# A change to a kernel

A Trainium2 kernel in Tile for eight cores. Each change is traced through the code before it is run; then its result is given, and at the end why.

## The kernel

This version passes the check below. Lines that stand in the diff are not repeated here, as marked.

~~~python
# ... lines 1 to 3 stand in the diff
from concourse import bass, mybir
from concourse.libnrt import PhysicalAddress, logical_to_physical_core_id
from concourse.kernels.custom_comms.operand import get_peer_info
F32 = mybir.dt.float32
BF = mybir.dt.bfloat16
ALU = mybir.AluOpType
ACTF = mybir.ActivationFunctionType
AX = mybir.AxisListType
ET = mybir.EngineType
P = 128
SHIFT = 30.0
GROUPS = [list(range(8))]
def input_shard_spec():
    return {
        "x": (("core_a", "core_b"), "hbm", None),
        "ctx_768": (("core_a", "core_b"), "hbm", None),
    }
def _rope_tables():
    inv_freq = 1.0 / 10000.0 ** (np.arange(0, 32, 2, dtype=np.float32) / 32)
# ... lines 23 to 29 stand in the diff
    return get_peer_info(arm.pa, PhysicalAddress.from_phys(phys, node_id=arm.node_id_4))
def kernel(tc, ins, outs):
    nc = tc.nc
    out = outs[0]
    pid = nc.sync.partition_id()
    half = pid % 2
# ... lines 36 to 87 stand in the diff
        nc.sync.dma_start(w1o_sb[:], ins["L1_xattn_wout"].rearrange("(k p) n -> p k n", p=P))
# ... lines 89 to 109 stand in the diff
            return t[g][:, KN:KN + VN].rearrange("p (k h d) -> p k h d", k=4, d=65)
        def v1_ap(t):
            return t[:, K1N:K1N + V1N].rearrange("p (k h d) -> p k h d", k=4, d=33)
# ... lines 113 to 122 stand in the diff
        xh = sb.tile([P, 4, 512], BF, name="xh", tag="xh")
        for b in range(2):
            for n in (2 * b, 2 * b + 1):
                nc.vector.bn_stats(st[:, n, :], x_sb[:, n, :])
                nc.vector.bn_aggr(mv[:, n, :], st[:, n, :])
            sl = slice(2 * b, 2 * b + 2)
            nc.vector.tensor_scalar(rstd[:, sl], mv[:, sl, 1], 1e-5, None, ALU.add)
            nc.gpsimd.tensor_tensor(rstd[:, sl], rstd[:, sl], mhalf[:, 0:2], ALU.pow)
            for n in (2 * b, 2 * b + 1):
# ... lines 132 to 191 stand in the diff
            nc.vector.scalar_tensor_tensor(x1[:, q, :], ps[:], 0.125, x1[:, q, :], ALU.mult, ALU.add)
            nc.vector.bn_stats(rst[:, q, :], x1[:, q, :])
            nc.vector.bn_aggr(rmv[:, q, :], rst[:, q, :])
            nc.vector.scalar_tensor_tensor(rr[:, q:q + 1], rmv[:, q, 0:1], rmv[:, q, 0:1], rmv[:, q, 1:2],
                                           ALU.mult, ALU.add)
            nc.vector.tensor_scalar(rr[:, q:q + 1], rr[:, q:q + 1], 1e-5, None, ALU.add)
# ... lines 198 to 204 stand in the diff
                                        xn[:, 2 * b + n, k * P:(k + 1) * P], ident[:])
            nc.vector.tensor_copy(xnT[:, :, b * 256:(b + 1) * 256], ps[:].rearrange("p (k c) -> p k c", k=4))
        def rope_norm(ps, tab, writes, qscale):
            raw = wk2.tile([P, 512], BF, name="raw", tag="raw")
            t1 = wk2.tile([P, 512], BF, name="t1", tag="t1")
            t2 = wk2.tile([P, 512], BF, name="t2", tag="t2")
# ... lines 211 to 217 stand in the diff
            nsb = tab[:, 2, :].unsqueeze(1).broadcast_to([P, 16, 16])
            psb = tab[:, 3, :].unsqueeze(1).broadcast_to([P, 16, 16])
            nc.vector.tensor_tensor(t1[:].rearrange("p (h d) -> p h d", d=32),
                                    raw[:].rearrange("p (h d) -> p h d", d=32), cosb, ALU.mult)
            nc.vector.tensor_tensor(o4[:, :, 0, :], r4[:, :, 1, :], nsb, ALU.mult)
            nc.vector.tensor_tensor(o4[:, :, 1, :], r4[:, :, 0, :], psb, ALU.mult)
            nc.vector.tensor_tensor(t1[:], t1[:], t2[:], ALU.add)
            nc.vector.tensor_tensor(t2[:], t1[:], t1[:], ALU.mult)
            nc.vector.tensor_reduce(ss[:], t2[:].rearrange("p (h d) -> p h d", d=32), AX.X, ALU.add)
            nc.vector.tensor_scalar(ss[:], ss[:], 1e-24, qscale, ALU.max, ALU.mult)
# ... lines 228 to 259 stand in the diff
            def wr(t1, rnb):
                for par in range(2):
                    nc.vector.tensor_tensor(
                        q1t[:, q, par, :].rearrange("p (h a d) -> p h a d", a=2, d=32)[:, :, par, :],
# ... lines 264 to 300 stand in the diff
                cc.wait_inc(cc.sems[0], inc, acquire=[ev[:]])
            nc.sync.dma_start(o5[:, q, :, :].rearrange("r p d -> p r d"), ev[:])
        def pair_send(pieces, name):
            with tc.collective(replica_groups=GROUPS, shared_outs=[d[:] for d, _ in pieces],
                               sems=len(pieces), stream=name) as cc:
                for arm in tc.SwitchCoreId([ET.Pool], n=128):
                    pr = _peer(arm, (arm.logical % 8) ^ 1)
                    for (d, s), sem in zip(pieces, cc.sems):
                        cc.remote_dma(d[:], s[:], remote_sem=sem, pid=pr.peer_pid, routing_id=pr.peer_routing_id,
                                      dma_engine_mask=pr.peer_dma_mask)
                        cc.wait_inc(sem, bin(pr.peer_dma_mask).count("1"), acquire=[d[:]])
        chunks = []
        for p in range(8):
            for kp in range(2):
                chunks.append(("A", 0, p, kp))
        for p in range(8):
            for kp in range(2, 4):
                chunks.append(("B", 0, p, kp))
# ... lines 319 to 328 stand in the diff
            return (KVo, kt) if kt < 4 else (KVr, kt - 4)
        def S(i):
            kind, b, u, kk = chunks[i]
            s = psS.tile([P, 2, 512], F32, name="S", tag="S")
            if kind != "D":
                for j in range(2):
                    T, kt = src0(2 * kk + j)
                    for h in range(2):
                        r = slice(64 * h, 64 * h + 64)
                        nc.tensor.matmul(s[:, h, j * 256:(j + 1) * 256],
                                         lhsT=kt_ap(T, u // 4, u % 4)[r, kt * P:(kt + 1) * P],
                                         rhs=QT[r, u, b * 256:(b + 1) * 256], start=True, stop=True,
                                         skip_group_check=True)
            else:
# ... lines 343 to 350 stand in the diff
            pt = pP.tile([P, 2, 512], BF, name="Pt", tag="Pt")
            nc.scalar.activation(pt[:], st_S.pop(i)[:], ACTF.Exp, bias=(0.0 if kind == "D" else -SHIFT))
            st_P[i] = pt
        def A(i):
            kind, b, u, kk = chunks[i]
            pt = st_P.pop(i)
            if kind != "D":
                first, last = kk == (2 if kind == "B" else 0), kk == (1 if kind == "A" else 3)
                if first:
                    acc[0] = psA.tile([P, 512], F32, name="acc", tag="acc")
                a = acc[0]
                for j in range(2):
                    T, kt = src0(2 * kk + j)
                    for h in range(2):
                        for q in range(2):
                            o = (h * 2 + q) * 65
                            nc.tensor.matmul(a[:, o:o + 65],
                                             lhsT=pt[:, h, j * 256 + q * P:j * 256 + (q + 1) * P],
                                             rhs=v_ap(T, u // 4)[:, kt, 2 * (u % 4) + h, :],
                                             start=(first and j == 0 and h == 0 and q == 0),
                                             stop=(last and j == 1), skip_group_check=True)
                if last:
                    if kind == "A":
                        nc.vector.tensor_copy(part[:, u, :], a[:, 0:260])
                        return
                    tot = wk2.tile([P, 260], F32, name="tot", tag="tot")
                    if kind == "B":
                        nc.vector.tensor_tensor(tot[:], a[:, 0:260], part[:, u, :], ALU.add)
                    else:
                        nc.vector.tensor_copy(tot[:], a[:, 0:260])
                    tv = tot[:].rearrange("p (h q d) -> p h q d", h=2, d=65)
                    dsl = D0[:, 2 * u:2 * u + 2, 2 * b:2 * b + 2]
                    rc = wk2.tile([P, 2, 2], F32, name="rc", tag="rc")
                    nc.vector.tensor_copy(dsl, tv[:, :, :, 64])
                    nc.vector.reciprocal(rc[:], dsl)
                    nc.vector.tensor_tensor(
                        O[:, 2 * b:2 * b + 2, u * P:(u + 1) * P].rearrange("p q (h d) -> p h q d", h=2),
                        tv[:, :, :, 0:64], rc[:].unsqueeze(3).broadcast_to([P, 2, 2, 64]), ALU.mult)
            else:
                if kk == 0:
# ... lines 391 to 494 stand in the diff
~~~

## The check

Each version is built for the chip and then run in the instruction-level simulator with its race detector on. The run must end, and the outputs must be finite and agree with the reference within bounds. A version can fail by a data race, a semaphore race, a deadlock, NaN or inf, wrong values, a read of memory that it has not written, or a refusal by the build. The simulator fills memory that was never written with NaN and refuses most reads of bytes that still belong to an earlier tile. Tile gives a tile its slot at its first write; tiles of one tag take their slots in the order in which the code first writes them, while other ready work may be reordered; a deadlock over slots is found when the kernel is built.

## Change 1, to the kernel above

~~~diff
--- before.py
+++ after.py
@@ -1,3 +1,4 @@
+import ml_dtypes
 import numpy as np
 from collections import deque
 from contextlib import ExitStack
@@ -23,7 +24,7 @@
     t = np.arange(1024, dtype=np.float32)
     fr = np.einsum("i,j->ij", t, inv_freq).astype(np.float32)
     c, s = np.cos(fr), np.sin(fr)
-    return np.ascontiguousarray(np.concatenate([c, c, -s, s], axis=-1).astype(np.float32))
+    return np.ascontiguousarray(np.concatenate([c, c, -s, s], axis=-1).astype(ml_dtypes.bfloat16))
 def _peer(arm, rank):
     base = arm.logical - arm.logical % 8
     phys = logical_to_physical_core_id(base + rank, arm.node_id_4)
@@ -36,52 +37,52 @@
     x_d = ins["x"].rearrange("a t d -> (a t) d")
     ctx_d = ins["ctx_768"].rearrange("a t d -> (a t) d")
     rope = nc.inline_tensor(_rope_tables(), name="rope_tab")
-    ident_d = nc.inline_tensor(np.eye(128, dtype=np.float32), name="ident_tab")
+    ident_d = nc.inline_tensor(np.eye(128).astype(ml_dtypes.bfloat16), name="ident_tab")
     with ExitStack() as es:
         sb = es.enter_context(tc.tile_pool(name="sb", bufs=1))
         wk2 = es.enter_context(tc.tile_pool(name="wk2", bufs=2))
         pP = es.enter_context(tc.tile_pool(name="pP", bufs=6))
         psS = es.enter_context(tc.psum_pool(name="psS", bufs=3))
-        psA = es.enter_context(tc.psum_pool(name="psA", bufs=1))
-        psM = es.enter_context(tc.psum_pool(name="psM", bufs=1))
+        psA = es.enter_context(tc.psum_pool(name="psA", bufs=2))
         mhalf = sb.tile([P, 16], F32, name="mhalf")
         nc.gpsimd.memset(mhalf[:], -0.5)
         ident = sb.tile([P, P], BF, name="ident")
-        nc.gpsimd.dma_start(ident[:], ident_d[:, :])
         gam = sb.tile([P, 4], F32, name="gam")
         bet = sb.tile([P, 4], F32, name="bet")
         nw = sb.tile([P, 4], F32, name="nw")
         bo = sb.tile([P, 512], BF, name="bo")
         x_sb = sb.tile([P, 4, 512], BF, name="x_sb")
         ctx_sb = sb.tile([P, 4, 384], BF, name="ctx_sb")
-        x_r = x_d[:, :].rearrange("(n p) d -> p n d", p=P)
-        nc.sync.dma_start(x_sb[:, 0:2, :], x_r[:, 0:2, :])
-        nc.scalar.dma_start(ctx_sb[:], ctx_d[:, :].rearrange("(n p) d -> p n d", p=P))
         wk_sb = sb.tile([P, 3, 1024], BF, name="wk_sb")
-        wq_sb = sb.tile([P, 4, 1024], BF, name="wq_sb")
+        wq_sb = sb.tile([P, 4, 1024], BF, name="wq_sb", tag="wq")
         wv_sb = sb.tile([P, 3, 1024], BF, name="wv_sb")
         wo_sb = sb.tile([P, 8, 512], BF, name="wo_sb")
         w1q_sb = sb.tile([P, 4, 512], BF, name="w1q_sb")
         w1kv_sb = sb.tile([P, 3, 1024], BF, name="w1kv_sb")
         w1o_sb = sb.tile([P, 4, 512], BF, name="w1o_sb")
+        rtab = sb.tile([P, 4, 4, 16], BF, name="rtab")
+        x_r = x_d[:, :].rearrange("(n p) d -> p n d", p=P)
+        ctx_r = ctx_d[:, :].rearrange("(n p) d -> p n d", p=P)
         wk_r = ins["L0_xattn_Wk"].rearrange("(k p) n -> p k n", p=P)
         wq_r = ins["L0_xattn_Wq"].rearrange("(k p) n -> p k n", p=P)
         wv_r = ins["L0_xattn_Wv"].rearrange("(k p) n -> p k n", p=P)
-        nc.sync.dma_start(wk_sb[:, :, 0:512], wk_r[:, :, 0:512])
-        nc.scalar.dma_start(wq_sb[:, :, 0:512], wq_r[:, :, 0:512])
+        nc.sync.dma_start(x_sb[:, 0:2, :], x_r[:, 0:2, :])
+        nc.scalar.dma_start(ident[:], ident_d[:, :])
+        nc.scalar.dma_start(ctx_sb[:], ctx_r)
         with nc.allow_non_contiguous_dma(reason="small"):
             nc.gpsimd.dma_start(gam[:], ins["L0_xattn_gamma"].rearrange("(k p) -> p k", p=P))
             nc.gpsimd.dma_start(bet[:], ins["L0_xattn_beta"].rearrange("(k p) -> p k", p=P))
             nc.gpsimd.dma_start(nw[:], ins["L1_xattn_norm_w"].rearrange("(k p) -> p k", p=P))
-        nc.gpsimd.dma_start(bo[:], ins["L0_xattn_bo"].rearrange("(o n) -> o n", o=1).broadcast_to([P, 512]))
+        nc.sync.dma_start(wk_sb[:, :, 0:256], wk_r[:, :, 0:256])
+        nc.scalar.dma_start(wq_sb[:, :, 0:256], wq_r[:, :, 0:256])
         nc.sync.dma_start(wv_sb[:, :, 0:512], wv_r[:, :, 0:512])
+        nc.sync.dma_start(wk_sb[:, :, 256:1024], wk_r[:, :, 256:1024])
+        nc.sync.dma_start(wq_sb[:, :, 256:1024], wq_r[:, :, 256:1024])
         nc.sync.dma_start(x_sb[:, 2:4, :], x_r[:, 2:4, :])
-        nc.sync.dma_start(wk_sb[:, :, 512:1024], wk_r[:, :, 512:1024])
-        nc.sync.dma_start(wq_sb[:, :, 512:1024], wq_r[:, :, 512:1024])
         nc.sync.dma_start(wv_sb[:, :, 512:1024], wv_r[:, :, 512:1024])
-        rtab = sb.tile([P, 4, 4, 16], BF, name="rtab")
-        rtab_f = sb.tile([P, 4, 64], F32, name="rtab_f")
-        nc.sync.dma_start(rtab_f[:], rope[bass.ds(half * 512, 512), :].rearrange("(n p) c -> p n c", p=P))
+        nc.sync.dma_start(bo[:], ins["L0_xattn_bo"].rearrange("(o n) -> o n", o=1).broadcast_to([P, 512]))
+        nc.sync.dma_start(rtab[:].rearrange("p n a b -> p n (a b)"),
+                          rope[bass.ds(half * 512, 512), :].rearrange("(n p) c -> p n c", p=P))
         nc.sync.dma_start(w1kv_sb[:], ins["L1_xattn_wkv"].rearrange("(k p) n -> p k n", p=P))
         nc.sync.dma_start(wo_sb[:], ins["L0_xattn_Wo"].rearrange("(k p) n -> p k n", p=P))
         nc.sync.dma_start(w1q_sb[:], ins["L1_xattn_wq"].rearrange("(k p) n -> p k n", p=P))
@@ -89,21 +90,21 @@
         KN, VN = 4 * 512, 4 * 8 * 65
         ctxT = sb.tile([P, 3, 512], BF, name="ctxT")
         hT = sb.tile([P, 4, 512], BF, name="hT", tag="hT")
-        KVo = [sb.tile([P, KN + VN], BF, name=f"KVo{g}", tag=f"big{g}") for g in range(2)]
-        KVr = [sb.tile([P, KN + VN], BF, name=f"KVr{g}", tag=f"big{2 + g}") for g in range(2)]
+        KVo = [sb.tile([P, KN + VN], BF, name=f"KVo{g}") for g in range(2)]
+        KVr = [sb.tile([P, KN + VN], BF, name=f"KVr{g}") for g in range(2)]
         QT = sb.tile([P, 8, 512], BF, name="QT")
-        part = sb.tile([P, 8, 260], F32, name="part")
-        O = sb.tile([P, 4, 1024], BF, name="O")
-        OT = sb.tile([P, 8, 512], BF, name="OT")
+        part = sb.tile([P, 8, 260], F32, name="part", tag="part")
+        O = sb.tile([P, 4, 1024], BF, name="O", tag="O")
+        OT = sb.tile([P, 8, 512], BF, name="OT", tag="OT")
         x1 = sb.tile([P, 4, 512], F32, name="x1")
         K1N, V1N = 4 * 512, 4 * 16 * 33
         KV1o = sb.tile([P, K1N + V1N], BF, name="KV1o")
         KV1r = sb.tile([P, K1N + V1N], BF, name="KV1r")
-        Q1z = sb.tile([P, 2, 4, 2, 256], BF, name="Q1z")
+        Q1z = sb.tile([P, 4, 4, 2, 128], BF, name="Q1z")
         q1t = sb.tile([P, 4, 2, 512], BF, name="q1t")
         k1n = sb.tile([P, 4, 512], BF, name="k1n")
         D0 = sb.tile([P, 16, 4], F32, name="D0")
-        D1 = sb.tile([P, 16, 4], F32, name="D1")
+        D1 = sb.tile([P, 4, 16], F32, name="D1")
         def kt_ap(t, g, p4):
             return t[g][:, p4 * 512:(p4 + 1) * 512]
         def v_ap(t, g):
@@ -113,10 +114,13 @@
         for g in range(2):
             nc.vector.memset(v_ap(KVo, g)[:, :, :, 64:65], 1.0)
         nc.vector.memset(v1_ap(KV1o)[:, :, :, 32:33], 1.0)
-        def misc(name, shape, dt):
-            return psM.tile(shape, dt, name=name, tag="misc")
-        def pro(name, shape, dt):
+        def ring(name, shape, dt):
             return psS.tile(shape, dt, name=name, tag="S")
+        def ecopy(eng, dst, src):
+            if eng == "a":
+                nc.scalar.copy(dst, src)
+            else:
+                nc.vector.tensor_copy(dst, src)
         st = sb.tile([P, 4, 6], F32, name="st")
         mv = sb.tile([P, 4, 2], F32, name="mv")
         rstd = sb.tile([P, 4], F32, name="rstd")
@@ -132,60 +136,67 @@
                 nc.vector.tensor_scalar(xh[:, n, :], x_sb[:, n, :], mv[:, n, 0:1], rstd[:, n:n + 1],
                                         ALU.subtract, ALU.mult)
         nc.gpsimd.memset(q1t[:], 0.0)
-        nc.gpsimd.tensor_copy(rtab[:].rearrange("p n a b -> p n (a b)"), rtab_f[:])
         for n in range(4):
             nc.gpsimd.tensor_tensor(x1[:, n, :], x_sb[:, n, :], bo[:], ALU.add)
-        def t_ctx(al, ks):
-            ps = al("tp", [P, 1024], BF)
-            for i, k in enumerate(ks):
+        def t_ctx():
+            ps = ring("tp", [P, 2048], BF)
+            for k in range(3):
                 for n in range(4):
-                    nc.tensor.transpose(ps[:, (i * 4 + n) * P:(i * 4 + n + 1) * P],
+                    nc.tensor.transpose(ps[:, (k * 4 + n) * P:(k * 4 + n + 1) * P],
                                         ctx_sb[:, n, k * P:(k + 1) * P], ident[:])
-            w = len(ks) * 512
-            nc.vector.tensor_copy(ctxT[:, ks[0]:ks[-1] + 1, :].rearrange("p k c -> p (k c)"), ps[:, 0:w])
-        def t_h(al, b):
-            ps = al("tp", [P, 1024], BF)
+            nc.scalar.copy(ctxT[:, 0:2, :].rearrange("p k c -> p (k c)"), ps[:, 0:1024])
+            nc.vector.tensor_copy(ctxT[:, 2, :], ps[:, 1024:1536])
+        def t_h(b, acts):
+            ps = ring("tp", [P, 1024], BF)
             for k in range(4):
                 for n in range(2):
                     nc.tensor.transpose(ps[:, (k * 2 + n) * P:(k * 2 + n + 1) * P],
                                         xh[:, 2 * b + n, k * P:(k + 1) * P], ident[:])
             for k in range(4):
-                nc.vector.tensor_scalar(hT[:, k, b * 256:(b + 1) * 256], ps[:, k * 256:(k + 1) * 256],
-                                        gam[:, k:k + 1], bet[:, k:k + 1], ALU.mult, ALU.add)
-        def q_proj(al, b, p2):
-            ps = al("qp", [P, 2, 256], F32)
-            for i in range(2):
-                p = 2 * p2 + i
+                o, i = hT[:, k, b * 256:(b + 1) * 256], ps[:, k * 256:(k + 1) * 256]
+                if k in acts:
+                    nc.scalar.activation(o, i, ACTF.Identity, bias=bet[:, k:k + 1], scale=gam[:, k:k + 1])
+                else:
+                    nc.vector.tensor_scalar(o, i, gam[:, k:k + 1], bet[:, k:k + 1], ALU.mult, ALU.add)
+        def q_proj(b, p0, np_, e):
+            ps = ring("qp", [P, 4, 256], F32)
+            for i in range(np_):
+                p = p0 + i
                 for k in range(4):
                     nc.tensor.matmul(ps[:, i, :], lhsT=wq_sb[:, k, p * P:(p + 1) * P],
                                      rhs=hT[:, k, b * 256:(b + 1) * 256], start=(k == 0), stop=(k == 3))
-            nc.vector.tensor_copy(QT[:, 2 * p2:2 * p2 + 2, b * 256:(b + 1) * 256], ps[:, 0:2, :])
-        def k_proj(al, p):
-            ps = al("kp", [P, 512], F32)
-            for k in range(3):
-                nc.tensor.matmul(ps[:, 0:512], lhsT=wk_sb[:, k, p * P:(p + 1) * P],
-                                 rhs=ctxT[:, k, :], start=(k == 0), stop=(k == 2))
-            nc.vector.tensor_copy(kt_ap(KVo, p // 4, p % 4), ps[:, 0:512])
-        def v_proj(al, kt, g):
-            ps = al("vp", [P, 512], F32)
-            for k in range(3):
-                nc.tensor.matmul(ps[:, 0:512], lhsT=ctxT[:, k, kt * P:(kt + 1) * P],
-                                 rhs=wv_sb[:, k, g * 512:(g + 1) * 512], start=(k == 0), stop=(k == 2))
-            nc.vector.tensor_copy(v_ap(KVo, g)[:, kt, :, 0:64], ps[:, 0:512].rearrange("p (h d) -> p h d", d=64))
-        def ot_tr(b, g):
-            ps = misc("otp", [P, 4, 256], BF)
-            for i in range(4):
+                if i % 2:
+                    ecopy(e[i // 2], QT[:, p - 1:p + 1, b * 256:(b + 1) * 256], ps[:, i - 1:i + 1, :])
+        def k_proj(p0, e):
+            ps = ring("kp", [P, 2, 512], F32)
+            for i, ei in enumerate(e):
+                p = p0 + i
+                for k in range(3):
+                    nc.tensor.matmul(ps[:, i, :], lhsT=wk_sb[:, k, p * P:(p + 1) * P],
+                                     rhs=ctxT[:, k, :], start=(k == 0), stop=(k == 2))
+                ecopy(ei, kt_ap(KVo, p // 4, p % 4), ps[:, i, :])
+        def v_proj(kt0, g, e):
+            ps = ring("vp", [P, 2, 512], F32)
+            for i, ei in enumerate(e):
+                kt = kt0 + i
+                for k in range(3):
+                    nc.tensor.matmul(ps[:, i, :], lhsT=ctxT[:, k, kt * P:(kt + 1) * P],
+                                     rhs=wv_sb[:, k, g * 512:(g + 1) * 512], start=(k == 0), stop=(k == 2))
+                ecopy(ei, v_ap(KVo, g)[:, kt, :, 0:64], ps[:, i, :].rearrange("p (h d) -> p h d", d=64))
+        def ot_tr(b):
+            ps = ring("otp", [P, 8, 256], BF)
+            for p in range(8):
                 for n in range(2):
-                    p = 4 * g + i
-                    nc.tensor.transpose(ps[:, i, n * P:(n + 1) * P], O[:, 2 * b + n, p * P:(p + 1) * P], ident[:])
-            nc.vector.tensor_copy(OT[:, 4 * g:4 * g + 4, b * 256:(b + 1) * 256], ps[:])
+                    nc.tensor.transpose(ps[:, p, n * P:(n + 1) * P], O[:, 2 * b + n, p * P:(p + 1) * P], ident[:])
+                if p % 4 == 3:
+                    nc.vector.tensor_copy(OT[:, p - 3:p + 1, b * 256:(b + 1) * 256], ps[:, p - 3:p + 1, :])
         rst = sb.tile([P, 4, 6], F32, name="rst")
         rmv = sb.tile([P, 4, 2], F32, name="rmv")
         rr = sb.tile([P, 4], F32, name="rr")
         xn = sb.tile([P, 4, 512], BF, name="xn", tag="xh")
         xnT = sb.tile([P, 4, 512], BF, name="xnT", tag="hT")
         def wo_proj(q):
-            ps = misc("wo", [P, 512], F32)
+            ps = ring("wo", [P, 512], F32)
             for p in range(8):
                 nc.tensor.matmul(ps[:], lhsT=OT[:, p, q * P:(q + 1) * P], rhs=wo_sb[:, p, :],
                                  start=(p == 0), stop=(p == 7))
@@ -198,7 +209,7 @@
             nc.gpsimd.tensor_tensor(rr[:, q:q + 1], rr[:, q:q + 1], mhalf[:, 0:1], ALU.pow)
             nc.vector.tensor_scalar(xn[:, q, :], x1[:, q, :], rr[:, q:q + 1], None, ALU.mult)
         def xn_tr(b):
-            ps = misc("tp", [P, 1024], BF)
+            ps = ring("tp", [P, 1024], BF)
             for k in range(4):
                 for n in range(2):
                     nc.tensor.transpose(ps[:, (k * 2 + n) * P:(k * 2 + n + 1) * P],
@@ -211,7 +222,7 @@
             ss = wk2.tile([P, 16], F32, name="ss", tag="ss")
             rn = wk2.tile([P, 16], F32, name="rn", tag="rn")
             rnb = wk2.tile([P, 16], BF, name="rnb", tag="rnb")
-            nc.vector.tensor_copy(raw[:], ps[:])
+            nc.vector.tensor_copy(raw[:], ps)
             r4 = raw[:].rearrange("p (h a d) -> p h a d", a=2, d=16)
             o4 = t2[:].rearrange("p (h a d) -> p h a d", a=2, d=16)
             cosb = tab[:, 0:2, :].rearrange("p a d -> p (a d)").unsqueeze(1).broadcast_to([P, 16, 32])
@@ -228,32 +239,28 @@
             nc.gpsimd.tensor_tensor(rn[:], ss[:], mhalf[:], ALU.pow)
             nc.vector.tensor_copy(rnb[:], rn[:])
             writes(t1, rnb)
-        def k1_proj(kt):
-            ps = misc("k1p", [P, 512], F32)
-            for k in range(3):
-                nc.tensor.matmul(ps[:], lhsT=ctxT[:, k, kt * P:(kt + 1) * P],
-                                 rhs=w1kv_sb[:, k, 0:512], start=(k == 0), stop=(k == 2))
+        def kv1_proj(kt, e):
+            ps = ring("k1p", [P, 2, 512], F32)
+            for i in range(2):
+                for k in range(3):
+                    nc.tensor.matmul(ps[:, i, :], lhsT=ctxT[:, k, kt * P:(kt + 1) * P],
+                                     rhs=w1kv_sb[:, k, i * 512:(i + 1) * 512], start=(k == 0), stop=(k == 2))
             def wr(t1, rnb):
                 nc.vector.tensor_tensor(k1n[:, kt, :].rearrange("p (h d) -> p h d", d=32),
                                         t1[:].rearrange("p (h d) -> p h d", d=32),
                                         rnb[:].unsqueeze(2).broadcast_to([P, 16, 32]), ALU.mult)
-            rope_norm(ps, rtab[:, kt], wr, 1.0)
-        def v1_proj(kt):
-            ps = misc("vp", [P, 512], F32)
-            for k in range(3):
-                nc.tensor.matmul(ps[:], lhsT=ctxT[:, k, kt * P:(kt + 1) * P],
-                                 rhs=w1kv_sb[:, k, 512:1024], start=(k == 0), stop=(k == 2))
-            nc.vector.tensor_copy(v1_ap(KV1o)[:, kt, :, 0:32], ps[:].rearrange("p (h d) -> p h d", d=32))
-        def k1_tr(t2):
-            ps = misc("k1t", [P, 1024], BF)
-            for i in range(2):
-                t = 2 * t2 + i
+            ecopy(e, v1_ap(KV1o)[:, kt, :, 0:32], ps[:, 1, :].rearrange("p (h d) -> p h d", d=32))
+            rope_norm(ps[:, 0, :], rtab[:, kt], wr, 1.0)
+        def k1_tr():
+            ps = ring("k1t", [P, 2048], BF)
+            for t in range(4):
                 for j in range(4):
-                    nc.tensor.transpose(ps[:, (i * 4 + j) * P:(i * 4 + j + 1) * P],
+                    nc.tensor.transpose(ps[:, (t * 4 + j) * P:(t * 4 + j + 1) * P],
                                         k1n[:, j, t * P:(t + 1) * P], ident[:])
-            nc.vector.tensor_copy(KV1o[:, t2 * 1024:(t2 + 1) * 1024], ps[:])
+                if t % 2:
+                    nc.vector.tensor_copy(KV1o[:, (t - 1) * 512:(t + 1) * 512], ps[:, (t - 1) * 512:(t + 1) * 512])
         def q1_proj(q):
-            ps = misc("q1p", [P, 512], F32)
+            ps = ring("q1p", [P, 512], F32)
             for k in range(4):
                 nc.tensor.matmul(ps[:], lhsT=xnT[:, k, q * P:(q + 1) * P], rhs=w1q_sb[:, k, :],
                                  start=(k == 0), stop=(k == 3))
@@ -264,37 +271,31 @@
                         t1[:].rearrange("p (h a d) -> p h a d", a=2, d=32)[:, :, par, :],
                         rnb[:].rearrange("p (h a) -> p h a", a=2)[:, :, par].unsqueeze(2).broadcast_to([P, 8, 32]),
                         ALU.mult)
-            rope_norm(ps, rtab[:, q], wr, 1.0 / 32.0)
-        def q1_tr(b, t2):
-            ps = misc("q1tp", [P, 1024], BF)
-            i = 0
-            for t in (2 * t2, 2 * t2 + 1):
-                for par in range(2):
-                    for n in range(2):
-                        nc.tensor.transpose(ps[:, i * P:(i + 1) * P], q1t[:, 2 * b + n, par, t * P:(t + 1) * P],
-                                            ident[:])
-                        i += 1
-            nc.vector.tensor_copy(Q1z[:, b, 2 * t2:2 * t2 + 2].rearrange("p t a c -> p (t a c)"), ps[:])
+            rope_norm(ps[:], rtab[:, q], wr, 1.0 / 32.0)
+        def q1_tr(q):
+            ps = ring("q1tp", [P, 1024], BF)
+            for i in range(8):
+                t, par = i // 2, i % 2
+                nc.tensor.transpose(ps[:, i * P:(i + 1) * P], q1t[:, q, par, t * P:(t + 1) * P], ident[:])
+            nc.vector.tensor_copy(Q1z[:, q].rearrange("p t a c -> p (t a c)"), ps[:])
         O1 = sb.tile([P, 4, 512], BF, name="O1", tag="xh")
         O1T = sb.tile([P, 4, 512], BF, name="O1T", tag="hT")
         yb = sb.tile([P, 4, 512], BF, name="yb")
         evs = {}
-        def o1_tr(b):
-            ps = misc("o1t", [P, 1024], BF)
-            for k in range(4):
-                for n in range(2):
-                    nc.tensor.transpose(ps[:, (k * 2 + n) * P:(k * 2 + n + 1) * P],
-                                        O1[:, 2 * b + n, k * P:(k + 1) * P], ident[:])
-            nc.vector.tensor_copy(O1T[:, :, b * 256:(b + 1) * 256], ps[:].rearrange("p (k c) -> p k c", k=4))
-        def w1o_proj(q, al=misc):
-            ps = al("w1o", [P, 512], F32)
+        def o1_tr(q):
+            ps = ring("o1t", [P, 512], BF)
+            for k in range(4):
+                nc.tensor.transpose(ps[:, k * P:(k + 1) * P], O1[:, q, k * P:(k + 1) * P], ident[:])
+            nc.vector.tensor_copy(O1T[:, :, q * P:(q + 1) * P], ps[:].rearrange("p (k c) -> p k c", k=4))
+        def w1o_proj(q):
+            ps = ring("w1o", [P, 512], F32)
             for k in range(4):
                 nc.tensor.matmul(ps[:], lhsT=O1T[:, k, q * P:(q + 1) * P], rhs=w1o_sb[:, k, :],
                                  start=(k == 0), stop=(k == 3))
             nc.vector.tensor_tensor(yb[:, q, :], ps[:], x1[:, q, :], ALU.add)
         o5 = out.rearrange("b (h n p) d -> (b h) n p d", h=2, p=P)
         def send_out(q):
-            ev = sb.tile([P, 8, 512], BF, name=f"ev{q}", tag=f"big{q}")
+            ev = sb.tile([P, 8, 512], BF, name=f"ev{q}", tag=("wq", "part", "OT", "O")[q])
             with tc.collective(replica_groups=GROUPS, shared_outs=[ev[:]], sems=1, stream=f"out{q}") as cc:
                 inc = cc.remote_dma_broadcast_einops(ev[:], yb[:, q, :], remote_sem=cc.sems[0],
                                                      repeat="R p f -> S p R f")
@@ -319,10 +320,10 @@
         for p in range(8):
             for kp in range(4):
                 chunks.append(("C", 1, p, kp))
-        for b in range(2):
-            for t in range(4):
+        for q in range(4):
+            for tp in range(2):
                 for kt in range(8):
-                    chunks.append(("D", b, t, kt))
+                    chunks.append(("D", q, tp, kt))
         n = len(chunks)
         st_S, st_P, acc = {}, {}, {}
         def src0(kt):
@@ -343,8 +344,11 @@
                 T, kt = (KV1o, kk) if kk < 4 else (KV1r, kk - 4)
                 for h in range(2):
                     r = slice(64 * h, 64 * h + 64)
-                    nc.tensor.matmul(s[:, h, :], lhsT=T[r, u * 512 + kt * P:u * 512 + (kt + 1) * P],
-                                     rhs=Q1z[r, b, u].rearrange("p a c -> p (a c)"), start=True, stop=True)
+                    for tt in range(2):
+                        c = (2 * u + tt) * 512 + kt * P
+                        nc.tensor.matmul(s[:, h, tt * 256:(tt + 1) * 256], lhsT=T[r, c:c + P],
+                                         rhs=Q1z[r, b, 2 * u + tt].rearrange("p a c -> p (a c)"),
+                                         start=True, stop=True, skip_group_check=True)
             st_S[i] = s
         def E(i):
             kind = chunks[i][0]
@@ -391,104 +395,87 @@
                     acc[0] = psA.tile([P, 512], F32, name="acc", tag="acc")
                 a = acc[0]
                 T, kt = (KV1o, kk) if kk < 4 else (KV1r, kk - 4)
-                for h in range(4):
-                    for q in range(2):
-                        o = (h * 2 + q) * 33
-                        nc.tensor.matmul(a[:, o:o + 33],
-                                         lhsT=pt[:, h // 2, (h % 2) * 256 + q * P:(h % 2) * 256 + (q + 1) * P],
-                                         rhs=v1_ap(T)[:, kt, 4 * u + h, :],
-                                         start=(kk == 0 and h == 0 and q == 0), stop=(kk == 7),
-                                         skip_group_check=True)
+                for i in range(8):
+                    tt, h, par = i // 4, (i // 2) % 2, i % 2
+                    c = tt * 256 + par * P
+                    nc.tensor.matmul(a[:, i * 33:(i + 1) * 33], lhsT=pt[:, h, c:c + P],
+                                     rhs=v1_ap(T)[:, kt, 8 * u + i, :],
+                                     start=(kk == 0 and i == 0), stop=(kk == 7), skip_group_check=True)
                 if kk == 7:
                     tot = wk2.tile([P, 264], F32, name="tot1", tag="tot1")
                     nc.vector.tensor_copy(tot[:], a[:, 0:264])
-                    tv = tot[:].rearrange("p (h q d) -> p h q d", h=4, d=33)
-                    dsl = D1[:, 4 * u:4 * u + 4, 2 * b:2 * b + 2]
-                    rc = wk2.tile([P, 4, 2], F32, name="rc1", tag="rc1")
-                    nc.vector.tensor_copy(dsl, tv[:, :, :, 32])
+                    tv = tot[:].rearrange("p (h d) -> p h d", d=33)
+                    dsl = D1[:, b, 8 * u:8 * u + 8]
+                    rc = wk2.tile([P, 8], F32, name="rc1", tag="rc1")
+                    nc.vector.tensor_copy(dsl, tv[:, :, 32])
                     nc.vector.reciprocal(rc[:], dsl)
                     nc.vector.tensor_tensor(
-                        O1[:, 2 * b:2 * b + 2, u * P:(u + 1) * P].rearrange("p q (h d) -> p h q d", h=4),
-                        tv[:, :, :, 0:32], rc[:].unsqueeze(3).broadcast_to([P, 4, 2, 32]), ALU.mult)
+                        O1[:, b, u * 256:(u + 1) * 256].rearrange("p (h d) -> p h d", d=32),
+                        tv[:, :, 0:32], rc[:].unsqueeze(2).broadcast_to([P, 8, 32]), ALU.mult)
         for k in range(4):
             nc.gpsimd.tensor_scalar(w1q_sb[:, k, :], w1q_sb[:, k, :], nw[:, k:k + 1], 0.0, ALU.mult, ALU.add)
         man = tc.manual_schedule(engines={ET.PE, ET.Activation})
         man.__enter__()
-        t_ctx(pro, [0, 1])
-        t_ctx(misc, [2])
-        k_proj(pro, 0)
-        t_h(pro, 0)
-        q_proj(misc, 0, 0)
+        t_ctx()
+        k_proj(0, "av")
+        t_h(0, (1, 3))
+        q_proj(0, 0, 2, "v")
         tasks = deque()
         def add(d, fn, *a):
             tasks.append((d, lambda: fn(*a)))
+        add(0, v_proj, 0, 0, "va")
+        add(0, v_proj, 2, 0, "va")
+        add(0, k_proj, 2, "av")
+        add(0, q_proj, 0, 2, 2, "v")
+        add(2, k_proj, 4, "av")
+        add(2, q_proj, 0, 4, 4, "va")
+        add(3, v_proj, 0, 1, "va")
+        add(3, v_proj, 2, 1, "va")
+        add(4, k_proj, 6, "va")
+        add(4.5, lambda: pair_send([(KVr[g], KVo[g]) for g in range(2)], "kv0"))
+        add(6, t_h, 1, ())
+        add(7, q_proj, 1, 0, 4, "va")
+        add(8, q_proj, 1, 4, 4, "va")
         for kt in range(4):
-            add(0, v_proj, misc, kt, 0)
-        add(0, k_proj, misc, 1)
-        add(1, k_proj, misc, 2)
-        add(1, q_proj, misc, 0, 1)
-        add(2, k_proj, misc, 3)
-        add(2, lambda: None)
-        add(3, k_proj, misc, 4)
-        add(3, q_proj, misc, 0, 2)
-        for kt in range(4):
-            add(3 + kt / 4, v_proj, misc, kt, 1)
-        add(4, k_proj, misc, 5)
-        add(5, k_proj, misc, 6)
-        add(5, q_proj, misc, 0, 3)
-        add(6, k_proj, misc, 7)
-        add(6.5, lambda: pair_send([(KVr[g], KVo[g]) for g in range(2)], "kv0"))
-        add(8, t_h, misc, 1)
-        for p2 in range(4):
-            add(9 + 2 * p2, q_proj, misc, 1, p2)
-            add(10 + 2 * p2, k1_proj, p2)
-        for kt in range(4):
-            add(16 + kt, v1_proj, kt)
-        add(18, k1_tr, 0)
-        add(18.5, k1_tr, 1)
+            add(10 + 2 * kt, kv1_proj, kt, "v")
+        add(18, k1_tr)
         add(18.6, lambda: pair_send([(KV1r, KV1o)], "kv1"))
-        add(19, ot_tr, 0, 0)
-        add(19.5, ot_tr, 0, 1)
-        add(20.5, wo_proj, 0)
-        add(21.5, wo_proj, 1)
+        add(18, ot_tr, 0)
+        add(20, wo_proj, 0)
+        add(22, wo_proj, 1)
         add(24, xn_tr, 0)
         add(25, q1_proj, 0)
         add(26, q1_proj, 1)
-        add(29, q1_tr, 0, 0)
-        add(30, q1_tr, 0, 1)
-        add(34, ot_tr, 1, 0)
-        add(34.5, ot_tr, 1, 1)
+        add(28, q1_tr, 0)
+        add(29, q1_tr, 1)
+        add(34, ot_tr, 1)
         add(35, wo_proj, 2)
-        add(36, wo_proj, 3)
+        add(37, wo_proj, 3)
         add(39, xn_tr, 1)
         add(40, q1_proj, 2)
         add(41, q1_proj, 3)
-        add(44, q1_tr, 1, 0)
-        add(45, q1_tr, 1, 1)
-        add(50, o1_tr, 0)
-        add(51, w1o_proj, 0)
-        add(52, lambda: (w1o_proj(1), send_out(0), send_out(1)))
-        S(0)
-        E(0)
-        S(1)
-        E(1)
+        add(43, q1_tr, 2)
+        add(44, q1_tr, 3)
+        for q in range(3):
+            add(42 + 8 * q, o1_tr, q)
+            add(43 + 8 * q, w1o_proj, q)
+            add(43 + 8 * q, send_out, q)
+        for j in (0, 1):
+            S(j)
+            E(j)
         nper = n // 2
         for m in range(nper):
-            while tasks and tasks[0][0] <= m:
-                tasks.popleft()[1]()
             for j in (2 * m + 2, 2 * m + 3):
                 if j < n:
                     S(j)
                     E(j)
-            for j in (2 * m - 1, 2 * m):
-                if 0 <= j:
-                    A(j)
-        A(n - 1)
+            while tasks and tasks[0][0] <= m:
+                tasks.popleft()[1]()
+            for j in (2 * m, 2 * m + 1):
+                A(j)
         while tasks:
             tasks.popleft()[1]()
-        o1_tr(1)
-        w1o_proj(2)
-        send_out(2)
+        o1_tr(3)
         w1o_proj(3)
         send_out(3)
         man.__exit__(None, None, None)
~~~

### Trace

1. Hunks in order.
   - `ml_dtypes` is imported. The rope and identity tables become bfloat16.
   - Pools: `psM` goes and `psA` takes `bufs=2`.
   - Loads are reordered and split. `ident` moves to the scalar queue and `bo` to sync. `rtab` is loaded directly, and `rtab_f` and its Pool copy go.
   - Tags: `wq`, `part`, `O` and `OT` become hosts for `ev{q}`; the `big` tags go.
   - `Q1z` is [P,4,4,2,128] and `D1` is [P,4,16].
   - Every projection and transpose takes a `psS` slot through `ring`. Some evacuations move to the scalar engine.
   - D chunks become (q, tp, kt).
   - Tasks get new times, and the loop order becomes S/E, tasks, A.

2. PSUM space. An `S` slot is 2·512·4 = 4096 bytes, two banks; three slots are six banks. `acc` takes one bank twice. The total is 8 of 8. The `ring` shapes [P,2048] BF, [P,8,256] BF, [P,4,256] F32 and [P,2,512] F32 are each 4096 bytes, so they fit. In SBUF, `ev` is 8192 bytes; `wq`, `O` and `OT` are 8192 and `part` is 8320. Nothing grows, and `rtab_f` frees 1 KiB.

3. DMA dtypes. A cast needs the Pool queue, as the Trainium skill says for DMA. `ident_d` and `rope` are now bfloat16 into BF tiles, so no cast is left on scalar or sync. The sync load of `bo` is legal if that input is bfloat16. Its dtype is not printed; `x` and the projection weights already go into BF tiles over sync and scalar, which points to bfloat16 inputs. This stays a small residue.

4. First writers of split weights. `k_proj(0, "av")` reads `wk_sb` columns 0:256 and `q_proj(0, 0, 2, "v")` reads `wq_sb` 0:256; both slices are loaded. The remainders 256:1024 follow on sync. `wv` arrives as 0:512 and 512:1024. All columns are covered.

5. Two engines on one bank. `t_ctx` writes columns 0:1536. Scalar reads 0:1024 (exactly bank 0) and vector reads 1024:1536 (bank 1). `k_proj`, `v_proj` and `kv1_proj` use one bank per `i`. In `q_proj`, pairs i=0,1 and i=2,3 occupy separate banks, and each pair is copied after its second group ends. `t_h(0, (1, 3))` has both scalar and vector reading one 2 KiB bank. Is that a collision? Tile orders any same-bank pair of two engines inside one tensor, so the reads alternate. Closed.

6. Accumulation bits. In `q_proj` the second group's `start` clears bits in the bank, but the first group has already ended, and the Trainium skill's PSUM page says bits are cleared, not data. D scores use `start=True` twice in one bank for tt=0,1, each a complete one-matmul result. Row halves h=0 and h=1 write different banks, so no two row tiles share a bank within a chunk. In D's A, `start` is set only at kk=0, i=0; the other seven column ranges find clear bits and overwrite. The 264 columns fit the bank.

7. D indices. `S` takes block 2u+tt, rows 64h, and `Q1z[r, b, 2u+tt]` flattened as (par, token). The head is 4(2u+tt)+2h+par = 8u+i with i = 4tt+2h+par. A decodes `tt, h, par = i // 4, (i // 2) % 2, i % 2` and reads `pt[:, h, tt*256+par*128]` against V head 8u+i. `O1` gets u·256+i·32, which is the same head. `q1_tr` writes t, par in that order, matching `Q1z[:, q]` flattened. `k1_tr` puts block t, token tile j at t·512+j·128, as S reads. Closed.

8. First trips of the loop. S(0) and S(1) use u=0, which is ready. m=0: S(2), S(3) use u=1, ready from the prologue; then tasks write V group 0, K 2-3 and Q 2-3; then A(0), A(1) read V group 0. m=1 and m=2 use u=2 and 3. m=3 needs u=4: `k_proj(4)` and `q_proj(0,4,4)` ran at m=2. A(8) at m=4 needs V group 1, made at m=3. m=5 needs u=6: `k_proj(6)` ran at m=4. All four V and four K calls precede `pair_send` at m=5.

9. Middle trips. S(16) at m=7 reads `KVr`, received by the send traced at m=5. S(32) at m=15 needs b=1 queries, made by m=8. A(31) at m=15 finishes O for b=0; `ot_tr(0)` sits behind the 18.6 entry and runs at m=19. `KV1o` is sent then too. S(64) at m=31 needs `q1_tr(0)`, run at m=28. S(80) at m=39, S(96) at m=47 and S(112) at m=55 follow q1_tr at 29, 43 and 44.

10. Slot deadlock: `xh` tag. A(71) at m=35 writes `O1` while `xn` still has later accessors (`wo_proj(3)` at 37, `xn_tr(1)` at 39). Can PE stall before 39? The O1 write waits on vector, which is outside the manual schedule (`engines={ET.PE, ET.Activation}`), so other ready vector work passes it. Its `tot1` is one of two slots, and `acc` is released by the `tot` copy. A(79) comes after the tasks of m=39 and takes the second `tot1`. A third is needed only at A(87), m=43, when `xn` is free. No cycle. On `hT`, `xnT` is last read by `q1_proj(3)` at 41, before `o1_tr(0)` at 44.

11. `S` ring deadlock. Each task tile is evacuated by vector or scalar work that needs no later PE instruction. `rope_norm` needs Pool's `pow`, and Pool may be waiting in `pair_send`; that wait depends on the peer's K and V, which the peer finishes without anything later. The prologue fills slots 0,1,2,0 and then S(0), S(1) take 1 and 2. `pP` holds at most four of six `Pt` tiles.

12. Output. The deque runs q1_tr(2) at 43, then q1_tr(3), o1_tr(0), w1o and send_out(0) at 44. o1_tr(1) at 50 follows A(95) at 47; o1_tr(2) at 58 follows A(111) at 55; the tail follows A(127) at m=63. Hosts of `ev`: `wq` is last read at m=8, `part` by A(31), `OT` at 37, `O` at 34, all before sends at 44, 51, 59 and the end. Could a remote core write `ev0` while `wq` is live here? `shared_outs=[ev[:]]` still makes each landing tile part of its collective, with one semaphore and stream each, as before; the handshake's internals are not printed.

13. Remaining operands. Scalar `Identity` takes [P,1] F32 `gam` and `bet` as scale and bias. `rope_norm(ps[:, 0, :], ...)` and `ps[:]` match `tensor_copy(raw[:], ps)`. No call to `misc` or `pro` remains.

14. Weighing. No certain fault was found. The riskiest new access is `ev{q}` landing in reused working buffers, closed by the tags' last reads in step 12 and by `shared_outs`. The `O1` slot wait closes with `xn_tr(1)` at m=39. The dtype of `bo` is the residual doubt. The forecast is a pass.

Verdict before the run: it passes the check (chance of passing: 83 in 100).

### Result

The version passed the check.

## Why change 1 passed

A near version read memory that it had not written, or went out of bounds:

~~~text
concourse.bass_interp.WorkerFailure: Worker process crashed during simulation: 1 (exit code 1), 2 (exit code 1), 3 (exit code 1), 4 (exit code 1), 5 (exit code 1), 6 (exit code 1), 7 (exit code 1), 8 (exit code 1)
Worker 1 raised RuntimeError: Attempt to read data for sbuf tensor KVo0_149 (id: 24) accessed memory that's uninitialized
(The other workers' errors are in this exception's `raised`, and on stderr.)
~~~

From that version to this one:

~~~diff
--- before.py
+++ after.py
@@ -418,5 +418,5 @@
         man.__enter__()
         t_ctx()
-        k_proj(0, "a")
+        k_proj(0, "av")
         t_h(0, (1, 3))
         q_proj(0, 0, 2, "v")
@@ -426,11 +426,10 @@
         add(0, v_proj, 0, 0, "va")
         add(0, v_proj, 2, 0, "va")
-        add(0, k_proj, 1, "v")
-        add(1, k_proj, 2, "va")
-        add(1, q_proj, 0, 2, 2, "v")
-        add(2, k_proj, 4, "va")
-        add(2, v_proj, 0, 1, "va")
+        add(0, k_proj, 2, "av")
+        add(0, q_proj, 0, 2, 2, "v")
+        add(2, k_proj, 4, "av")
+        add(2, q_proj, 0, 4, 4, "va")
+        add(3, v_proj, 0, 1, "va")
         add(3, v_proj, 2, 1, "va")
-        add(3, q_proj, 0, 4, 4, "va")
         add(4, k_proj, 6, "va")
         add(4.5, lambda: pair_send([(KVr[g], KVo[g]) for g in range(2)], "kv0"))
~~~

The place where the near version broke is the start of the rewritten main loop. Each trip now issues `S(j)` and `E(j)` for `(2 * m + 2, 2 * m + 3)` before it pops tasks, so a K or Q block read in trip m must come from the prologue or from an earlier trip. The passing version keeps to that:
- `k_proj(0, "av")` writes K blocks 0 and 1, which `S(0)` to `S(3)` read.
- `k_proj, 2` and `q_proj, 0, 2, 2` run at m=0, before `S(4)` at m=1.
- `k_proj, 4` and `q_proj, 0, 4, 4` run at m=2, before `S(8)` at m=3.
- `k_proj, 6` runs at m=4, before `S(12)` at m=5.

The near version shows what this prevents. There `k_proj(0, "a")` wrote block 0 only, and `add(0, k_proj, 1, "v")` came after `S(2)` in the same trip. `S(2)` is chunk ("A", 0, 1, 0) and reads `KVo[0]` columns 512:768, the first half of block 1. The message reports uninitialized data in `KVo0`. It names no columns, but in the PE's code order `S(2)` is the first read of a `KVo0` block that nothing has written.

Before the change, tasks were popped ahead of `S(j)`, so K block 1 at time 0 was early enough. The rule comes from the code's order and the message: a manually scheduled PE read must come, in code order, after the scalar or vector copy that writes its operand.

On a chip. No chip run of this version is shown, and a pass in the simulator leaves that open.

The trace in hindsight. The forecast was right. Step 8 decided it: it walked m=0 to m=5 and found every K, Q and V block made before its reader.

Step 11 is false in "that wait depends on the peer's K and V". `cc.wait_inc` there has no `block_collective=True`, so it executes nothing and holds no engine; later accesses to `d[:]` wait. The conclusion that no cycle exists stands.

Step 14 ranked `ev{q}` as the riskiest access, while the near version broke at the task times that step 8 had closed.

Step 3 inferred the dtype of `bo`, and step 12 rested on a handshake that is not printed. The pass settles both for this run in the simulator.

To carry over. When a manually scheduled loop is changed to issue its reads before popping the tasks that produce operands, recount each first trip: every block so read must be written in the prologue or an earlier trip, not merely in the same one.
